# Graph network with edge-count matrices, norms, attention and routed experts

A Trainium2 kernel in raw Bass, and a series of changes to it. Each change is traced through the code, then its result is given.

The kernel builds a dense matrix of edge counts between 2560 padded nodes and then uses it in aggregation and attention; normalisation and routed-expert phases stand beside these, each phase with its own engine queues and semaphores. `phase_counts` handles 20 destination tiles: VectorE builds one-hot rows, TensorE sums their products in PSUM, and ScalarE copies the sums into one half of the double buffer `count_row`. TensorE transposes each tile in five blocks, ScalarE copies the halved result to `high` (fp16) and `count_turn` (fp32), gpsimd subtracts them into `low`, and the sync queue stores `count_row`, `high` and `low` to DRAM. Counting semaphores order the queues, several of them started above zero so that the first trip passes. `phase_gather` reads the stored tiles back block by block, and adds the `low` part in a `Fori` loop whose end is `m.has_low`.

## The inputs

The reference program's inputs, by name, type and shape:

~~~text
x: float32 [2500, 256]
src: int32 [80000]
dst: int32 [80000]
L0_gnn_W_l: float32 [256, 256]
L0_gnn_W_r: float32 [256, 256]
L0_gnn_b_r: float32 [256]
L0_ffn_Wr: float32 [256, 8]
L0_ffn_br: float32 [8]
L0_ffn_W1: float32 [8, 256, 512]
L0_ffn_b1: float32 [8, 512]
L0_ffn_W2: float32 [8, 512, 256]
L0_ffn_b2: float32 [8, 256]
L0_ffn_gamma: float32 [256]
L0_ffn_beta: float32 [256]
L1_gnn_W: float32 [256, 256]
L1_gnn_b: float32 [256]
L1_gnn_gamma: float32 [256]
L1_gnn_beta: float32 [256]
L1_ffn_router_w1: float32 [256, 128]
L1_ffn_router_b1: float32 [128]
L1_ffn_router_w2: float32 [128, 6]
L1_ffn_router_b2: float32 [6]
L1_ffn_expert_w1: float32 [6, 256, 256]
L1_ffn_expert_b1: float32 [6, 256]
L1_ffn_expert_w2: float32 [6, 256, 256]
L1_ffn_expert_b2: float32 [6, 256]
L1_ffn_expert_w3: float32 [6, 256, 256]
L1_ffn_expert_b3: float32 [6, 256]
L2_gnn_W1: float32 [256, 1024]
L2_gnn_b1: float32 [1024]
L2_gnn_W2: float32 [1024, 256]
L2_gnn_b2: float32 [256]
L2_ffn_gamma: float32 [256]
L2_ffn_beta: float32 [256]
L2_ffn_Wr: float32 [256, 8]
L2_ffn_br: float32 [8]
L2_ffn_W1: float32 [8, 256, 512]
L2_ffn_b1: float32 [8, 512]
L2_ffn_W2: float32 [8, 512, 256]
L2_ffn_b2: float32 [8, 256]
L3_gnn_W: float32 [256, 64]
L3_gnn_Wl: float32 [4, 64]
L3_gnn_Wr: float32 [4, 64]
L3_gnn_b: float32 [64]
L3_ffn_Wr: float32 [256, 8]
L3_ffn_br: float32 [8]
L3_ffn_W1: float32 [8, 256, 256]
L3_ffn_b1: float32 [8, 256]
L3_ffn_g1: float32 [8, 256]
L3_ffn_be1: float32 [8, 256]
L3_ffn_m1: float32 [8, 256]
L3_ffn_v1: float32 [8, 256]
L3_ffn_W2: float32 [8, 256, 256]
L3_ffn_b2: float32 [8, 256]
L3_ffn_g2: float32 [8, 256]
L3_ffn_be2: float32 [8, 256]
L3_ffn_m2: float32 [8, 256]
L3_ffn_v2: float32 [8, 256]
L3_ffn_Wo: float32 [8, 256, 256]
L3_ffn_bo: float32 [8, 256]
~~~

## The kernel

This version passes the check below. Parts that the changes do not touch are left out, as marked.

~~~python
from contextlib import ExitStack
import concourse.bass as bass
from concourse import mybir
F32 = mybir.dt.float32
F16 = mybir.dt.float16
I32 = mybir.dt.int32
ALU = mybir.AluOpType
ACT = mybir.ActivationFunctionType
AX = mybir.AxisListType
P = 128
N = 2500
D = 256
DK = D // P
NT = -(-N // P)
NP = NT * P
BLK = 512
NB = NP // BLK
TB = BLK // P
E = 80000
GC = 5
NG = E // (GC * P)
HALF = NP // 2
FH = 512
EXACT16 = 2048.0
Y_SCALE = 2048.0
AGG_SCALE = 2.0 / Y_SCALE
EPS = 1e-5
EXP_TOP = 88.7
BIG = 3.0e38
ds = bass.ds
class Steps:
    def __init__(self, eng, sem, base=0):
        self.eng, self.sem, self.n = eng, sem, base
# ... lines 34 to 41 left out
def rows(ap):
    return ap.rearrange("(k p) n -> p k n", p=P)
def per_partition(ap):
    return ap.rearrange("(k p) -> p k", p=P)
def phase_setup(nc, m, x, src, dst):
    sem = nc.alloc_semaphore
# ... lines 48 to 51 left out
    with (
        nc.sbuf_tensor("edge_i", [P, 2, GC * P], I32) as edge_i,
        nc.sbuf_tensor("edge_f", [P, 2, GC * P], F32) as edge_f,
        nc.sbuf_tensor("bounds", [P, 2, NT], F32) as bounds,
        nc.sbuf_tensor("tile_low", [P, 2], F32) as tile_low,
        nc.sbuf_tensor("group_no", [P, 2, NG], F32) as group_no,
        nc.sbuf_tensor("bounds_row", [P, 2, NG], F32) as bounds_row,
        nc.sbuf_tensor("touch", [P, 3, NG], F32) as touch,
        nc.sbuf_tensor("ends", [P, 4], F32) as ends,
        nc.psum_tensor("turn_ps", [P, 4, 4, P], F32) as ps,
        nc.Block() as block,
    ):
        @block.sync
        def _(sp):
            sp.dma_start(edge_i[0:NG, 0, :], src.rearrange("(p e) -> p e", p=NG)).then_inc(edges_in, 16)
            sp.dma_start(edge_i[0:NG, 1, :], dst.rearrange("(p e) -> p e", p=NG)).then_inc(edges_in, 16)
            sp.dma_start(m.x[:, 0:full, :], x[0:full * P, :].rearrange("(t p) d -> p t d", p=P)).then_inc(main_in, 16)
            sp.wait_ge(tail_zeroed, 1)
            sp.dma_start(m.x[0:N - full * P, full, :], x[full * P:N, :]).then_inc(tail_in, 16)
            sp.wait_ge(main_in, 16)
            sp.wait_ge(tail_in, 16)
        @block.gpsimd
        def _(pool):
            own = Steps(pool, made)
            pool.memset(m.x[:, full, :], 0.0).then_inc(tail_zeroed, 1)
            own.step(pool.memset(m.ones[:, :], 1.0))
            own.join(pool.memset(m.ident[:, :], 0.0))
            own.join(pool.affine_select(out=m.ident[:, :], in_=m.ident[:, :], compare_op=ALU.not_equal, fill=1.0,
                                        base=0, pattern=[[-1, P]], channel_multiplier=1))
            pool.tensor_scalar(m.half16[:, :], m.ident[:, :], 0.5, None, ALU.mult)
            own.step(pool.iota(m.src_no[:, :], pattern=[[1, NP]], base=-HALF, channel_multiplier=0,
                               allow_small_or_imprecise_dtypes=True))
            own.step(pool.iota(m.expert_no[:, :, :], pattern=[[0, NT], [1, 8]], base=-8, channel_multiplier=0,
                               allow_small_or_imprecise_dtypes=True))
            own.step(pool.iota(m.part_no[:, :], pattern=[[0, 1]], base=0, channel_multiplier=1,
                               allow_small_or_imprecise_dtypes=True))
            own.step(pool.iota(tile_low[:, 0:1], pattern=[[0, 1]], base=0, channel_multiplier=P,
                               allow_small_or_imprecise_dtypes=True))
            own.step(pool.iota(tile_low[:, 1:2], pattern=[[0, 1]], base=P, channel_multiplier=P,
                               allow_small_or_imprecise_dtypes=True))
            own.step(pool.iota(group_no[:, 0, :], pattern=[[1, NG]], base=-NG, channel_multiplier=0,
                               allow_small_or_imprecise_dtypes=True))
            own.step(pool.iota(group_no[:, 1, :], pattern=[[1, NG]], base=1, channel_multiplier=0,
                               allow_small_or_imprecise_dtypes=True))
        @block.vector
# ... lines 97 to 125 left out
        def _(pe):
            pe.wait_ge(made, 3)
            pe.wait_ge(dve_own, 2)
            for i in range(2):
                for k in range(GC):
                    n = i * GC + k
                    pe.transpose(ps[:, n // 4, n % 4, 0:NG], edge_f[0:NG, i, k * P:(k + 1) * P],
                                 m.ident[0:NG, 0:NG]).then_inc(turned, 1)
            pe.wait_ge(dve_own, 5)
            for i in range(2):
                pe.transpose(ps[0:NT, 3, i, 0:NG], bounds[0:NG, i, :], m.ident[0:NG, 0:NG]).then_inc(turned_rng, 1)
            pe.wait_ge(dve_own, 15 + 10)
            for i in range(2):
                pe.transpose(ps[0:1, 3, 2 + i, 0:NT], ends[0:NT, 2 + i:3 + i], m.ident[0:NT, 0:NT]).then_inc(turned_row, 1)
def phase_counts(nc, m):
    sem = nc.alloc_semaphore
    built, slot_free, summed = sem("onehots_built"), sem("onehots_used"), sem("counts_summed")
    row_out, turned, turned_out = sem("counts_copied"), sem("counts_turned"), sem("turned_copied")
    row_stored = [sem(f"counts_stored{u}") for u in range(2)]
    high_stored, low_stored = sem("high_stored"), sem("low_stored")
    low_done, moved = sem("low_done"), sem("dst_moved")
    with (
        nc.sbuf_tensor("hot_dst", [P, GC, P], F16) as hot_dst,
        nc.sbuf_tensor("hot_src", [P, GC, NP], F16) as hot_src,
        nc.sbuf_tensor("count_row", [P, 2, NP], F32) as count_row,
        nc.sbuf_tensor("count_turn", [P, NT, P], F32) as count_turn,
        nc.sbuf_tensor("turn_high", [P, NT, P], F16) as high,
        nc.sbuf_tensor("turn_low", [P, NT, P], F16) as low,
        nc.psum_tensor("count_ps", [P, NB, BLK], F32) as acc,
        nc.psum_tensor("cturn_ps", [P, 3, TB, P], F32) as tps,
        nc.Block() as block,
    ):
        dst_no = m.src_no[:, HALF:HALF + P]
        @block.vector
        def _(dve):
            used = dve.alloc_register("groups_built")
            dve.reg_mov(used, 0)
            with dve.Fori(0, NT) as t:
                first = dve.value_load(m.ranges[0:1, 0, ds(t, 1)], min_val=0, max_val=NG - 1)
                last = dve.value_load(m.ranges[0:1, 1, ds(t, 1)], min_val=1, max_val=NG)
                with dve.Fori(first, last) as g:
                    n = dve.snap(used)
                    for j in range(GC):
                        dve.wait_ge(slot_free, n * GC + (j + 1))
                        dve.tensor_scalar(hot_dst[:, j, :], dst_no, m.dst_col[:, ds(g * GC + j, 1)], None, ALU.is_equal)
                        dve.tensor_scalar(hot_src[:, j, :], m.src_no[:, :], m.src_col[:, ds(g * GC + j, 1)], None,
                                          ALU.is_equal).then_inc(built, 1)
                    dve.reg_add(used, used, 1)
                dve.wait_ge(built, dve.snap(used) * GC)
                dve.tensor_scalar(m.dst_col[:, :], m.dst_col[:, :], -float(P), None, ALU.add).then_inc(moved, 1)
                dve.wait_ge(moved, t + 1)
        @block.tensor
        def _(pe):
            used = pe.alloc_register("groups_used")
            pe.reg_mov(used, 0)
            pe.sem_inc(slot_free, GC)
            def sums(t):
                pe.wait_ge(row_out, t + 1)
                for b in range(NB):
                    pe.matmul(acc[:, b, :], m.zeros16[:, :], m.src_no[:, b * BLK:(b + 1) * BLK],
                              start=True, stop=False, skip_group_check=True)
                first = pe.value_load(m.ranges[0:1, 0, ds(t, 1)], min_val=0, max_val=NG - 1)
                last = pe.value_load(m.ranges[0:1, 1, ds(t, 1)], min_val=1, max_val=NG)
                with pe.Fori(first, last):
                    n = pe.snap(used)
                    for j in range(GC):
                        pe.wait_ge(built, n * GC + (j + 1))
                        for b in range(NB):
                            mm = pe.matmul(acc[:, b, :], hot_dst[:, j, :], hot_src[:, j, b * BLK:(b + 1) * BLK],
                                           start=False, stop=False, skip_group_check=True)
                        mm.then_inc(slot_free, 1)
                    pe.reg_add(used, used, 1)
                for b in range(NB):
                    mm = pe.matmul(acc[:, b, 0:2], m.zeros16[:, :], m.src_no[:, 0:2],
                                   start=False, stop=True, skip_group_check=True)
                mm.then_inc(summed, 1)
            def turn(t, u):
                pe.wait_ge(row_out, t + 2)
                for b in range(NB):
                    pe.wait_ge(turned_out, t * NB + max(1, b - 1))
                    for q in range(TB):
                        s = b * TB + q
                        mm = pe.transpose(tps[:, b % 3, q, :], count_row[:, u, s * P:(s + 1) * P], m.ident[:, :])
                    mm.then_inc(turned, 1)
            sums(0)
            with pe.Fori(0, NT // 2 - 1) as i:
                sums(i * 2 + 1)
                turn(i * 2, 0)
                sums(i * 2 + 2)
                turn(i * 2 + 1, 1)
            sums(NT - 1)
            turn(NT - 2, 0)
            turn(NT - 1, 1)
        @block.scalar
        def _(act):
            act.sem_inc(row_out, 1)
            act.sem_inc(turned_out, 1)
            def copy_row(t, u, stored):
                if stored is not None:
                    act.wait_ge(row_stored[u], stored)
                act.wait_ge(summed, t + 1)
                act.activation(count_row[:, u, :], acc[:, :, :].rearrange("p b n -> p (b n)"), ACT.Copy,
                               accum_out=m.deg[:, ds(t, 1)]).then_inc(row_out, 1)
            def copy_turned(t):
                act.wait_ge(high_stored, t * 16 + 16)
                act.wait_ge(low_done, t + 1)
                for b in range(NB):
                    act.wait_ge(turned, t * NB + (b + 1))
                    act.activation(high[:, b * TB:(b + 1) * TB, :], tps[:, b % 3, :, :], ACT.Copy, scale=0.5)
                    act.activation(count_turn[:, b * TB:(b + 1) * TB, :], tps[:, b % 3, :, :], ACT.Copy,
                                   scale=0.5).then_inc(turned_out, 1)
            copy_row(0, 0, None)
            with act.Fori(0, NT // 2 - 1) as i:
                copy_row(i * 2 + 1, 1, i * 16 + 16)
                copy_turned(i * 2)
                copy_row(i * 2 + 2, 0, i * 16 + 16)
                copy_turned(i * 2 + 1)
            copy_row(NT - 1, 1, NT // 2 * 16)
            copy_turned(NT - 2)
            copy_turned(NT - 1)
        @block.gpsimd
        def _(pool):
            pool.sem_inc(low_done, 1)
            with pool.Fori(0, NT) as t:
                pool.wait_ge(turned_out, (t + 1) * NB + 1)
                pool.wait_ge(low_stored, t * 16 + 16)
                pool.tensor_tensor(low[:, :, :], count_turn[:, :, :], high[:, :, :], ALU.subtract).then_inc(low_done, 1)
        @block.sync
        def _(sp):
            def pair(tiles):
                return tiles.rearrange("(a u) p n -> a u p n", u=2)
            sp.sem_inc(row_stored[1], 16)
            sp.sem_inc(high_stored, 16)
            sp.sem_inc(low_stored, 16)
            with sp.Fori(0, NT // 2) as i:
                for u in range(2):
                    t = i * 2 + u
                    sp.wait_ge(row_out, t + 2)
                    sp.dma_start(pair(m.A)[ds(i, 1), u, :, :].rearrange("a p n -> (a p) n"), count_row[:, u, :]).then_inc(row_stored[u], 16)
                    sp.wait_ge(turned_out, (t + 1) * NB + 1)
                    sp.dma_start(pair(m.AT_high)[ds(i, 1), u, :, :].rearrange("a p n -> (a p) n"),
                                 high[:, :, :].rearrange("p s n -> p (s n)")).then_inc(high_stored, 16)
                    sp.wait_ge(low_done, t + 2)
                    sp.dma_start(pair(m.AT_low)[ds(i, 1), u, :, :].rearrange("a p n -> (a p) n"),
                                 low[:, :, :].rearrange("p s n -> p (s n)")).then_inc(low_stored, 16)
            sp.wait_ge(row_stored[0], NT // 2 * 16)
            sp.wait_ge(row_stored[1], NT // 2 * 16 + 16)
            sp.wait_ge(high_stored, NT * 16 + 16)
            sp.wait_ge(low_stored, NT * 16 + 16)
def stats_steps(own, dve, st, mean, var, tmp):
    own.step(dve.tensor_tensor(mean, st[:, :, 1], st[:, :, 4], ALU.add))
    own.step(dve.tensor_tensor(tmp, st[:, :, 1], st[:, :, 4], ALU.subtract))
    own.join(dve.tensor_tensor(var, st[:, :, 2], st[:, :, 5], ALU.add))
    own.step(dve.tensor_scalar(mean, mean, 0.5, None, ALU.mult))
    own.step(dve.tensor_scalar(var, var, 1.0 / D, EPS, ALU.mult, ALU.add))
    own.join(dve.tensor_tensor(tmp, tmp, tmp, ALU.mult))
    own.join(dve.scalar_tensor_tensor(var, tmp, 0.25, var, ALU.mult, ALU.add))
def phase_norm(nc, m, name, src, out, outT=None, gamma=None, beta=None, scale=None, finish=None):
    sem = nc.alloc_semaphore
    dve_own, want_root, root, ready = (sem(f"{name}_{s}") for s in ("dve", "want_root", "root", "ready"))
    turned, turned_out, affine_in = (sem(f"{name}_{s}") for s in ("turned", "turned_out", "affine_in"))
    with (
        nc.sbuf_tensor(f"{name}_st", [P, NT, 6], F32) as st,
        nc.sbuf_tensor(f"{name}_mean", [P, NT], F32) as mean,
        nc.sbuf_tensor(f"{name}_var", [P, NT], F32) as var,
        nc.sbuf_tensor(f"{name}_tmp", [P, NT], F32) as tmp,
        nc.sbuf_tensor(f"{name}_gb", [P, 2, D], F32) as gb,
        nc.psum_tensor(f"{name}_ps", [P, 4, TB, P], F32) as ps,
        nc.Block() as block,
    ):
        @block.sync
        def _(sp):
            if gamma is not None:
                sp.dma_start(gb[:, 0, :], gamma.partition_broadcast(P)).then_inc(affine_in, 16)
                sp.dma_start(gb[:, 1, :], beta.partition_broadcast(P)).then_inc(affine_in, 16)
        @block.vector
        def _(dve):
            own = Steps(dve, dve_own)
            with dve.Fori(0, NT) as t:
                dve.bn_stats(st[:, ds(t, 1), :].rearrange("p a s -> p (a s)"),
                             src[:, ds(t, 1), :].rearrange("p a d -> p (a d)")).then_inc(dve_own, 1)
            own.n = NT
            dve.wait_ge(dve_own, NT)
# ... lines 309 to 314 left out
            for t in range(NT):
# ... lines 316 to 331 left out
                last.then_inc(ready, 1)
            if scale is not None:
                dve.wait_ge(turned, NB * DK)
                for t in range(NT):
                    dve.tensor_scalar(out[:, t, :], out[:, t, :], scale[:, t:t + 1], None, ALU.mult)
        @block.scalar
        def _(act):
            act.wait_ge(want_root, 1)
            act.activation(var[:, :], var[:, :], ACT.Sqrt).then_inc(root, 1)
            if outT is not None:
                for b in range(NB):
                    for k in range(DK):
                        n = b * DK + k
                        act.wait_ge(turned, n + 1)
                        act.activation(outT[:, k, b * BLK:(b + 1) * BLK],
                                       ps[:, n % 4, :, :].rearrange("p q n -> p (q n)"), ACT.Copy).then_inc(turned_out, 1)
        @block.tensor
        def _(pe):
            if outT is not None:
                for b in range(NB):
                    pe.wait_ge(ready, (b + 1) * TB)
                    for k in range(DK):
                        n = b * DK + k
                        if n >= 4:
                            pe.wait_ge(turned_out, n - 3)
                        for q in range(TB):
                            mm = pe.transpose(ps[:, n % 4, q, :], out[:, b * TB + q, k * P:(k + 1) * P], m.ident[:, :])
                        mm.then_inc(turned, 1)
def phase_degrees(nc, m):
# ... lines 361 to 363 left out
    with (
        nc.sbuf_tensor("deg_t", [P, 4, NT], F32) as t4,
        nc.sbuf_tensor("deg_diag", [P, 2, TB, P], F32) as dg,
        nc.sbuf_tensor("deg_top", [P, 2], F32) as top,
        nc.psum_tensor("deg_ps", [P, 2, BLK], F32) as ps,
        nc.psum_tensor("deg_top_ps", [P, BLK], F32) as top_ps,
        nc.Block() as block,
    ):
        @block.vector
        def _(dve):
            own = Steps(dve, dve_own)
            own.step(dve.tensor_scalar(t4[:, 0, :], m.deg[:, :], 1.0, None, ALU.max))
            own.step(dve.tensor_scalar(t4[:, 1, :], m.deg[:, :], 1.0, None, ALU.add))
            own.step(dve.tensor_scalar(t4[:, 2, :], m.deg[:, :], 1e-12, None, ALU.max))
            own.join(dve.tensor_scalar(t4[:, 3, :], m.deg[:, :], 0.0, None, ALU.is_gt))
            own.step(dve.reciprocal(m.inv_count[:, :], t4[:, 0, :]))
            dve.wait_ge(root, 1)
            own.step(dve.reciprocal(m.dinv_loop[:, :], t4[:, 1, :]))
            own.join(dve.reciprocal(t4[:, 2, :], t4[:, 2, :]))
            own.join(dve.tensor_tensor(m.dinv[:, :], t4[:, 2, :], t4[:, 3, :], ALU.mult))
            dve.tensor_reduce(top[:, 0:1], m.deg[:, :], AX.X, ALU.max).then_inc(topped, 1)
            dve.wait_ge(top_turned, 1)
            own.join(dve.tensor_reduce(top[0:1, 1:2], top_ps[0:1, 0:P], AX.X, ALU.max))
            own.join(dve.tensor_scalar(m.has_low[0:1, 0:1], top[0:1, 1:2], EXACT16, None, ALU.is_gt))
            for b in range(NB):
                if b >= 2:
                    dve.wait_ge(spread, b - 1)
                for q in range(TB):
                    t = b * TB + q
                    ins = dve.tensor_scalar(dg[:, b % 2, q, :], m.ident[:, :], m.dinv[:, t:t + 1], None, ALU.mult)
                ins.then_inc(diag, 1)
        @block.scalar
        def _(act):
            act.wait_ge(dve_own, 4)
            act.activation(t4[:, 1:3, :], t4[:, 1:3, :], ACT.Sqrt).then_inc(root, 1)
            for b in range(NB):
                act.wait_ge(spread, b + 1)
                act.activation(m.dinv_row[:, b * BLK:(b + 1) * BLK], ps[:, b % 2, :], ACT.Copy).then_inc(copied, 1)
        @block.tensor
        def _(pe):
            pe.wait_ge(topped, 1)
            pe.transpose(top_ps[0:1, 0:P], top[:, 0:1], m.ident[:, :]).then_inc(top_turned, 1)
            for b in range(NB):
                pe.wait_ge(diag, b + 1)
                if b >= 2:
                    pe.wait_ge(copied, b - 1)
                pe.matmul(ps[:, b % 2, :], m.ones[:, :], dg[:, b % 2, :, :].rearrange("p q n -> p (q n)"),
                          start=True, stop=True).then_inc(spread, 1)
def phase_transpose_weights(nc, m, mats):
    sem = nc.alloc_semaphore
    loaded, turned, copied = (sem(f"wturn_{s}") for s in ("loaded", "turned", "copied"))
    with (
        nc.sbuf_tensor("wturn_in", [P, len(mats), DK, D], F32) as w_in,
        nc.psum_tensor("wturn_ps", [P, 2, DK, D], F32) as ps,
# ... lines 418 to 420 left out
        def _(sp):
            for i, (w, _o) in enumerate(mats):
                sp.dma_start(w_in[:, i, :, :], rows(w)).then_inc(loaded, 16)
        @block.tensor
        def _(pe):
            pe.wait_ge(loaded, 16 * len(mats))
            for i in range(len(mats)):
                if i >= 2:
                    pe.wait_ge(copied, i - 1)
                for ko in range(DK):
                    for ki in range(DK):
                        mm = pe.transpose(ps[:, i % 2, ki, ko * P:(ko + 1) * P], w_in[:, i, ko, ki * P:(ki + 1) * P],
                                          m.ident[:, :])
                mm.then_inc(turned, 1)
        @block.vector
        def _(dve):
            for i, (_w, out_sb) in enumerate(mats):
                dve.wait_ge(turned, i + 1)
                dve.tensor_copy(out_sb[:, :, :], ps[:, i % 2, :, :]).then_inc(copied, 1)
def phase_gather(nc, m, name, y, kind, w=None, w_self=None, bias=None):
# ... lines 441 to 445 left out
    with (
        nc.sbuf_tensor(f"{name}_at", [P, 2, TB, NT, P], F16) as at,
        nc.sbuf_tensor(f"{name}_at_low", [P, TB, NT, P], F16) as at_low,
        nc.sbuf_tensor(f"{name}_y", [P, 2, NT, D], F16) as y2,
        nc.sbuf_tensor(f"{name}_agg", [P, DK, BLK], F32) as agg,
        nc.sbuf_tensor(f"{name}_self", [P, DK, BLK], F32) as own_x,
        nc.sbuf_tensor(f"{name}_bias", [P, D], F32) as bias_sb,
        nc.psum_tensor(f"{name}_ps", [P, DK, BLK], F32) as ps,
        nc.psum_tensor(f"{name}_lin", [P, TB, D], F32) as lin,
        nc.psum_tensor(f"{name}_lin2", [P, TB, D], F32) as lin2,
        nc.Block() as block,
    ):
        @block.sync
        def _(sp):
            if bias is not None:
                sp.dma_start(bias_sb[:, :], bias.partition_broadcast(P)).then_inc(bias_in, 16)
            for b in range(NB):
                if b >= 2:
                    sp.wait_ge(agg_mm, b - 1)
                sp.dma_start(at[:, b % 2, :, :, :].rearrange("p q s n -> p q (s n)"),
                             m.AT_high[b * TB:(b + 1) * TB, :, :].rearrange("t p n -> p t n")).then_inc(at_in[b % 2], 16)
                with sp.Fori(0, sp.value_load(m.has_low[0:1, 0:1], min_val=0, max_val=1)):
                    if b:
                        sp.wait_ge(low_used, b)
                    sp.dma_start(at_low[:, :, :, :].rearrange("p q s n -> p q (s n)"),
                                 m.AT_low[b * TB:(b + 1) * TB, :, :].rearrange("t p n -> p t n")).then_inc(low_in, 16)
        @block.tensor
        def _(pe):
            for b in range(NB):
                pe.wait_ge(at_in[b % 2], 16 * (b // 2 + 1))
                if b:
                    pe.wait_ge(agg_out, b)
                last = [(NT - 1, 1)]
                for k in range(DK):
                    for s in range(NT):
                        if b == 0:
                            pe.wait_ge(y_low, s // TB + 1)
                        for part in range(2):
                            if (s, part) not in last:
                                pe.matmul(ps[:, k, :], y2[:, part, s, k * P:(k + 1) * P], at[:, b % 2, :, s, :],
                                          start=(s == 0 and part == 0), stop=False, skip_group_check=True)
                    if kind == "loop":
                        for q in range(TB):
                            for part in range(2):
                                pe.matmul(ps[:, k, q * P:(q + 1) * P], y2[:, part, b * TB + q, k * P:(k + 1) * P],
                                          m.half16[:, :], start=False, stop=False, skip_group_check=True)
                with pe.Fori(0, pe.value_load(m.has_low[0:1, 0:1], min_val=0, max_val=1)):
                    pe.wait_ge(low_in, 16 * (b + 1))
                    for k in range(DK):
                        for s in range(NT):
                            for part in range(2):
                                mm = pe.matmul(ps[:, k, :], y2[:, part, s, k * P:(k + 1) * P], at_low[:, :, s, :],
                                               start=False, stop=False, skip_group_check=True)
                    mm.then_inc(low_used, 1)
                for k in range(DK):
                    for s, part in last:
                        mm = pe.matmul(ps[:, k, :], y2[:, part, s, k * P:(k + 1) * P], at[:, b % 2, :, s, :],
                                       start=False, stop=True, skip_group_check=True)
                mm.then_inc(agg_mm, 1)
                if kind == "keep":
                    continue
                pe.wait_ge(lin_out, b)
                if kind == "mean":
                    pe.wait_ge(selfed, b + 1)
                    for q in range(TB):
# ... lines 511 to 520 left out
        def _(act):
            for c in range(NB):
                act.activation(y2[:, 0, c * TB:(c + 1) * TB, :], y[:, c * TB:(c + 1) * TB, :], ACT.Copy,
                               scale=Y_SCALE).then_inc(y_high, 1)
            if kind == "keep":
                return
            for b in range(NB):
                act.wait_ge(lin_mm, b)
                if kind == "mean":
                    act.activation(own_x[:, :, :], m.xT[:, :, b * BLK:(b + 1) * BLK], ACT.Copy).then_inc(selfed, 1)
                act.wait_ge(agg_mm, b + 1)
                act.activation(agg[:, :, :], ps[:, :, :], ACT.Copy, scale=AGG_SCALE).then_inc(agg_out, 1)
        @block.vector
        def _(dve):
# ... lines 535 to 561 left out
def softmax_steps(own, dve, exp, lg, top, tmp, T, EX):
    def wide(a):
        return a.unsqueeze(2).to_broadcast([P, T, EX])
    own.join(dve.tensor_reduce(top, lg, AX.X, ALU.max))
    own.join(dve.tensor_tensor(lg, lg, wide(top), ALU.subtract))
# ... lines 567 to 570 left out
def top2_steps(own, dve, exp, lg, s, no, wd, T, EX):
    def wide(a):
        return a.unsqueeze(2).to_broadcast([P, T, EX])
    def pick(vals, top, at, hot):
        own.join(dve.tensor_reduce(top, vals, AX.X, ALU.max))
# ... lines 576 to 590 left out
def phase_route(nc, m, name, kind, EX, wr, br, bout, dest, base, wr1=None, br1=None):
    sem = nc.alloc_semaphore
    T = 1 if kind == "mean" else NT
# ... lines 594 to 596 left out
    KR = 1 if kind == "mlp" else DK
    s = Mem()
    with ExitStack() as ctx:
        sb = lambda n, shape, dt=F32: ctx.enter_context(nc.sbuf_tensor(f"{name}_{n}", shape, dt))
# ... lines 601 to 613 left out
        psl = ctx.enter_context(nc.psum_tensor(f"{name}_psl", [P, NT, EX], F32))
        psh = ctx.enter_context(nc.psum_tensor(f"{name}_psh", [P, 2, BLK], F32))
        pst = ctx.enter_context(nc.psum_tensor(f"{name}_pst", [P, 2, TB, P], F32))
        psm = ctx.enter_context(nc.psum_tensor(f"{name}_psm", [P, 2, BLK], F32))
# ... lines 618 to 621 left out
        def _(sp):
            sp.dma_start(wr_sb[:, :, :], rows(wr)).then_inc(loaded, 16)
            sp.dma_start(br_sb[:, :], br.partition_broadcast(P)).then_inc(loaded, 16)
            sp.dma_start(bo_sb[0:EX, :], bout).then_inc(loaded, 16)
            if kind == "mlp":
                sp.dma_start(w1_sb[:, :, :], rows(wr1)).then_inc(loaded, 16)
                sp.dma_start(b1_sb[:, :], per_partition(br1), allow_slow_non_contiguous=True).then_inc(loaded, 16)
# ... lines 629 to 667 left out
        def _(act):
            if kind == "mlp":
                act.wait_ge(loaded, 16 * nload)
                for b in range(NB):
                    act.wait_ge(pe_hid, b + 1)
                    act.activation(hid[:, b * BLK:(b + 1) * BLK], psh[:, b % 2, :], ACT.Relu,
                                   bias=b1_sb[:, 0:1]).then_inc(act_hid, 1)
            exps = {"mean": [lg, lg, s.d], "mlp": [lg, s.d], "top": [s.d], "dense": [lg]}[kind]
            for i, what in enumerate(exps):
                ap = what if what is s.d else lg[:, :, :]
                act.wait_ge(want_exp, i + 1)
                act.activation(ap, ap, ACT.Exp).then_inc(exped, 1)
            for b in range(NB):
                act.wait_ge(pe_own, 1 + b + 1)
                act.activation(wT[0:EX, b * TB:(b + 1) * TB, :], pst[0:EX, b % 2, :, :], ACT.Copy).then_inc(w_turned, 1)
        @block.vector
        def _(dve):
# ... lines 685 to 690 left out
            L = lg[:, :, :]
# ... lines 692 to 731 left out
def phase_experts(nc, m, name, EX, func, widths, mats, biases, dest, weight=None, picked=False, bn=None):
    sem = nc.alloc_semaphore
    NH = len(widths)
    FT = [w // P for w in widths]
    KT = [DK] + FT
    NL = NH + 1
    YC, HC = TB + 1, FT[-1] + 1
# ... lines 739 to 746 left out
    with ExitStack() as ctx:
        sb = lambda n, shape, dt=F32: ctx.enter_context(nc.sbuf_tensor(f"{name}_{n}", shape, dt))
# ... lines 749 to 752 left out
        if bn is not None:
            v_rows = [sb(f"vr{i}", [EX * FT[i], 5, P]) for i in range(NH)]
            v_sb = [sb(f"v{i}", [P, 5, EX * FT[i]]) for i in range(NH)]
            kept = [nc.dram_tensor(f"{name}_kept{i}", (P, 2, EX * FT[i]), F32, kind="Internal").ap() for i in range(NH)]
        h_ps = [ctx.enter_context(nc.psum_tensor(f"{name}_hps{i}", [P, FT[i], BLK], F32)) for i in range(NH)]
        y_ps = ctx.enter_context(nc.psum_tensor(f"{name}_yps", [P, TB, BLK], F32))
# ... lines 759 to 761 left out
        def load_pair(eng, e2):
            for u in range(2):
# ... lines 764 to 777 left out
                for i in range(NH):
                    if bn is None:
                        eng.dma_start(b_sb[i][:, u, 0, :], biases[i](e), allow_slow_non_contiguous=True).then_inc(w_in[u], 16)
                    else:
                        eng.dma_start(b_sb[i][:, u, :, :], kept[i][:, :, ds(e * FT[i], FT[i])]).then_inc(w_in[u], 16)
        @block.sync
        def _(sp):
            if picked:
                return
            if bn is not None:
                for i in range(NH):
                    for j, v in enumerate((biases[i],) + bn[i]):
                        sp.dma_start(v_rows[i][:, j, :], v.rearrange("e (f p) -> (e f) p", p=P)).then_inc(bn_in, 16)
                sp.wait_ge(bn_dve, 3)
                for i in range(NH):
                    sp.dma_start(kept[i], v_sb[i][:, 0:2, :]).then_inc(bn_kept, 16)
                sp.wait_ge(bn_kept, 16 * NH)
            load_pair(sp, 0)
            if pairs > 1:
                with sp.Fori(1, pairs) as e2:
                    load_pair(sp, e2)
        @block.gpsimd
        def _(pool):
            if picked:
                load_pair(pool, 0)
        @block.tensor
        def _(pe):
# ... lines 805 to 825 left out
            def last(e2, v):
# ... lines 827 to 829 left out
                for q in range(TB):
# ... lines 831 to 834 left out
                    mm.then_inc(y_mm, 1)
            def pair(e2, more):
                for v in range(per_pair):
                    if NH == 2:
                        layer1(e2, v)
                    if v + 1 < per_pair:
                        layer0(e2, v + 1)
                    elif more:
                        layer0(e2 + 1, 0)
                    last(e2, v)
            if bn is not None:
                pe.wait_ge(bn_in, 16 * 5 * NH)
                for i in range(NH):
                    R = EX * FT[i]
# ... lines 849 to 855 left out
            if pairs > 1:
                with pe.Fori(0, pairs - 1) as e2:
                    pair(e2, True)
            pair(pairs - 1, False)
        @block.scalar
        def _(act):
            for i in range(NH):
                act.sem_inc(h_act[i], FT[i])
            if bn is not None:
                act.wait_ge(bn_dve, 2)
                for i in range(NH):
                    act.activation(v_sb[i][:, 4, :], v_sb[i][:, 4, :], ACT.Sqrt).then_inc(bn_root, 1)
            def hidden(i, e2, v):
                u, b = v // NB, v % NB
                n = e2 * per_pair + v
                if i == NH - 1:
                    act.wait_ge(y_mm, n * TB + (YC - TB))
                else:
                    act.wait_ge(h_mm[i + 1], n * FT[i + 1] + (HC - FT[i + 1]))
                if b == 0:
                    act.wait_ge(w_in[u], (e2 + 1) * (16 * nload))
                for f in range(FT[i]):
                    act.wait_ge(h_mm[i], n * FT[i] + (f + 1 + (HC if i else 0)))
                    bias = b_sb[i][:, u, 0, f:f + 1]
                    scale = 1.0 if bn is None else b_sb[i][:, u, 1, f:f + 1]
                    act.activation(h_sb[i][:, b % 3, f, :], h_ps[i][:, f, :], func, bias=bias,
                                   scale=scale).then_inc(h_act[i], 1)
            def pair(e2, more):
                for v in range(per_pair):
                    if NH == 2:
                        hidden(1, e2, v)
                    if v + 1 < per_pair:
                        hidden(0, e2, v + 1)
                    elif more:
                        hidden(0, e2 + 1, 0)
            hidden(0, 0, 0)
            if pairs > 1:
                with act.Fori(0, pairs - 1) as e2:
                    pair(e2, True)
            pair(pairs - 1, False)
        @block.vector
        def _(dve):
            dve.sem_inc(y_add, TB)
            own = Steps(dve, sem(f"{name}_dve"))
            if bn is not None:
                dve.wait_ge(bn_root, 5 * NH)
                for i in range(NH):
                    R = EX * FT[i]
# ... lines 904 to 916 left out
                dve.sem_inc(bn_dve, 1)
            def pair(e2):
                for v in range(per_pair):
                    u, b = v // NB, v % NB
                    n = e2 * per_pair + v
                    for q in range(TB):
                        t = b * TB + q
                        dve.wait_ge(y_mm, n * TB + (q + 1 + YC))
                        if picked:
                            w = m.pair_w[:, u:u + 1]
                        elif weight is None:
                            w = m.ones[:, 0:1]
                        else:
                            w = weight[:, t, ds(e2 * 2 + u, 1)]
                        dve.scalar_tensor_tensor(dest[:, t, :], y_ps[:, q, 0:D], w, dest[:, t, :], ALU.mult,
                                                 ALU.add).then_inc(y_add, 1)
            if pairs > 1:
                with dve.Fori(0, pairs) as e2:
                    pair(e2)
            else:
                pair(0)
def phase_add_row(nc, m, name, row):
    sem = nc.alloc_semaphore
    row_in = sem(f"{name}_in")
    with nc.sbuf_tensor(f"{name}_row", [P, D], F32) as r, nc.Block() as block:
        @block.sync
        def _(sp):
            sp.dma_start(r[:, :], row.partition_broadcast(P)).then_inc(row_in, 16)
        @block.vector
        def _(dve):
            dve.wait_ge(row_in, 16)
            dve.tensor_tensor(m.x[:, :, :], m.x[:, :, :], r[:, :].unsqueeze(1).to_broadcast([P, NT, D]), ALU.add)
def phase_attention(nc, m, W, Wl, Wr, b):
    H, DO = 4, 64
    DA = DO + 1
    QN = NT // 4
# ... lines 953 to 958 left out
    with ExitStack() as ctx:
        def sb(n, shape, dt=F32):
            return ctx.enter_context(nc.sbuf_tensor(f"att_{n}", shape, dt))
# ... lines 962 to 973 left out
        S = m.xn[:, 0:4 * H, :].rearrange("p (a h c) d -> p a h (c d)", a=2, h=H)
# ... lines 975 to 979 left out
        ps = ctx.enter_context(nc.psum_tensor("att_ps", [P, 8, BLK], F32))
        with nc.Block() as block:
            @block.sync
            def _(sp):
                sp.dma_start(w_sb[:, :, :], rows(W)).then_inc(w_in, 16)
                for i, w in enumerate((Wl, Wr)):
                    sp.dma_start(wlr[:, i, :], w.rearrange("h d -> d h"), allow_slow_non_contiguous=True).then_inc(w_in, 16)
                sp.dma_start(bias[:, :], b.partition_broadcast(P)).then_inc(w_in, 16)
# ... lines 988 to 1013 left out
            def _(act):
                for c in range(NB):
                    act.wait_ge(xl_mm, c + 1)
                    act.activation(xlT[:, c * BLK:(c + 1) * BLK], ps[0:DO, c % 2, :], ACT.Copy).then_inc(xl_out, 1)
                for h in range(H):
                    for c in range(NB):
                        act.wait_ge(el_mm, h * NB + c + 1)
                        act.activation(G_src[:, h, c * BLK:(c + 1) * BLK], ps[:, 6 + (h * NB + c) % 2, :],
                                       ACT.Copy).then_inc(el_out, 1)
                for i, v in enumerate((G_dst[:, :, :], F_dst[:, :, :], F_src[:, :, :])):
                    act.wait_ge(ask, i + 1)
                    act.activation(v, v, ACT.Exp).then_inc(told, 1)
                for h in range(H):
                    act.wait_ge(ask, 4 + h)
                    act.activation(G_src[:, h, :], G_src[:, h, :], ACT.Exp).then_inc(told, 1)
            @block.vector
            def _(dve):
                own = Steps(dve, own_sem)
                def wide(v):
                    return v.unsqueeze(1).to_broadcast([P, NT, H])
                dve.wait_ge(w_in, 64)
                dve.tensor_copy(wl_wide[:, :, :], wlr[:, 0, :].unsqueeze(2).to_broadcast([DO, H, P])).then_inc(wide_done, 1)
# ... lines 1036 to 1054 left out
        with nc.Block() as block:
            @block.sync
            def _(sp):
                with sp.Fori(0, NB) as c:
                    for i in range(4):
                        sp.wait_ge(scored_d, c * NT + (i * QN + 1))
                        sp.wait_ge(scored_p, c * NT + (i * QN + 1))
                        sp.dma_start(a_sb[:, i % 2, :, :],
                                     m.A[i * QN:(i + 1) * QN, :, ds(c * BLK, BLK)].rearrange("t p n -> p t n")
                                     ).then_inc(a_in[i % 2], 16)
            def score(eng, c, s, lo, hi, scored):
# ... lines 1066 to 1070 left out
            HD = 2
# ... lines 1072 to 1114 left out
            @block.gpsimd
            def _(pool):
                pool.sem_inc(scored_p, QN + 1)
                with pool.Fori(0, NB) as c:
                    for s in range(NT):
                        pool.wait_ge(gained, c * (NT * H) + (s * H + (H - HD)))
                        pool.wait_ge(o_mm, c * (NT * H) + (s * H + 1))
                        score(pool, c, s, HD, H, scored_p)
            @block.scalar
            def _(act):
                act.sem_inc(o_out, 1)
                def exps(c):
                    for q in range(TB):
                        act.wait_ge(min_done, c * TB + (q + 1))
                        act.activation(neg[:, :, :], neg[:, :, :], ACT.Exp).then_inc(exp_done, 1)
                def copy(c):
                    act.wait_ge(o_mm, c * (NT * H) + (NT * H + H + 1))
                    act.activation(oT[:, :, :], ps[0:DA, 0:H, :], ACT.Copy).then_inc(o_out, 1)
                copy(0)
                with act.Fori(1, NB) as c:
                    exps(c - 1)
                    copy(c)
                exps(NB - 1)
# ... lines 1138 to 1162 left out
def phase_store(nc, m, out):
    stored = nc.alloc_semaphore("stored")
# ... lines 1165 to 1167 left out
        def _(sp):
            sp.dma_start(out[0:full * P, :].rearrange("(t p) d -> p t d", p=P), m.x[:, 0:full, :]).then_inc(stored, 16)
            sp.dma_start(out[full * P:N, :], m.x[0:N - full * P, full, :]).then_inc(stored, 16)
            sp.wait_ge(stored, 32)
def program(nc, i, out, upto=99):
    m = Mem()
    m.A = nc.dram_tensor("counts", (NT, P, NP), F32, kind="Internal").ap()
    m.AT_high, m.AT_low = (nc.dram_tensor(f"counts_t_{n}", (NT, P, NP), F16, kind="Internal").ap() for n in ("high", "low"))
    with ExitStack() as ctx:
        def sb(name, shape, dt=F32):
            return ctx.enter_context(nc.sbuf_tensor(name, shape, dt))
# ... lines 1179 to 1247 left out
def kernel(**inputs):
# ... lines 1249 to 1254 left out
    for name, value in inputs.items():
        a = _np.ascontiguousarray(value)
        arrays[f"in_{name}"] = a
        views[name] = nc.dram_tensor(f"in_{name}", a.shape, _mybir.dt.from_np(a.dtype), kind="ExternalInput").ap()
    out = nc.dram_tensor("out_x", (N, D), F32, kind="ExternalOutput").ap()
# ... lines 1260 to 1263 left out
~~~

## The check

Each version is built for the chip and then run in the instruction-level simulator with its race detector on. The run must end, and the outputs must be finite and agree with the reference within bounds. A version can fail by a data race (a PSUM bank conflict among them), a semaphore race, a deadlock, NaN or inf, wrong values, a read of memory that it has not written, or a refusal by the build. The simulator fills memory that was never written with NaN and refuses most reads of bytes that still belong to an earlier tile.

## Change 1, to the kernel above

~~~diff
--- before.py
+++ after.py
@@ -257,17 +257,18 @@
             sp.sem_inc(row_stored[1], 16)
             sp.sem_inc(high_stored, 16)
             sp.sem_inc(low_stored, 16)
-            with sp.Fori(0, NT // 2) as i:
+            tile = sp.alloc_register("tile_stored")
+            sp.reg_mov(tile, 0)
+            with sp.Fori(0, NT // 2):
                 for u in range(2):
-                    t = i * 2 + u
-                    sp.wait_ge(row_out, t + 2)
-                    sp.dma_start(pair(m.A)[ds(i, 1), u, :, :].rearrange("a p n -> (a p) n"), count_row[:, u, :]).then_inc(row_stored[u], 16)
-                    sp.wait_ge(turned_out, (t + 1) * NB + 1)
-                    sp.dma_start(pair(m.AT_high)[ds(i, 1), u, :, :].rearrange("a p n -> (a p) n"),
+                    t = sp.snap(tile)
+                    sp.wait_ge(low_done, t + 2)
+                    sp.dma_start(m.A[ds(t, 1), :, :].rearrange("a p n -> (a p) n"), count_row[:, u, :]).then_inc(row_stored[u], 16)
+                    sp.dma_start(m.AT_high[ds(t, 1), :, :].rearrange("a p n -> (a p) n"),
                                  high[:, :, :].rearrange("p s n -> p (s n)")).then_inc(high_stored, 16)
-                    sp.wait_ge(low_done, t + 2)
-                    sp.dma_start(pair(m.AT_low)[ds(i, 1), u, :, :].rearrange("a p n -> (a p) n"),
+                    sp.dma_start(m.AT_low[ds(t, 1), :, :].rearrange("a p n -> (a p) n"),
                                  low[:, :, :].rearrange("p s n -> p (s n)")).then_inc(low_stored, 16)
+                    sp.reg_add(tile, tile, 1)
             sp.wait_ge(row_stored[0], NT // 2 * 16)
             sp.wait_ge(row_stored[1], NT // 2 * 16 + 16)
             sp.wait_ge(high_stored, NT * 16 + 16)
~~~

The sync queue of `phase_counts` now indexes all three stores by a register `tile` and waits only on `low_done` before them. Two things are to be checked: whether `low_done` at `t + 2` implies that `count_row[:, u, :]` and `high` hold tile t in full, and whether every `row_stored[u]` wait in `copy_row` can be met with the store of `count_row` issued after `low_done`.

`low_done` starts at 1, so `t + 2` marks the end of tile t's subtraction. That subtraction waited for `turned_out` at `(t + 1) * NB + 1`: the starting 1 plus five counted `count_turn` activations per tile. Each `high` activation stands just before a counted one, and the Trainium skill's PSUM page calls the ScalarE queue strict FIFO. Those activations waited for `turned`, raised by `turn`, which waits for `row_out` at `t + 2`, the end of `copy_row` for tile t. Both `count_row[:, u, :]` and `high` therefore hold tile t. `tile` is snapped before `reg_add`, and ten trips of two give t = 0 to 19 with `u` as its parity.

`copy_row(i * 2 + 2, 0, i * 16 + 16)` needs the store of tile 2i, and `copy_row(i * 2 + 1, 1, i * 16 + 16)` that of tile 2i - 1, beyond the starting 16. In both cases the tile's `copy_turned` is earlier on the scalar queue, and its subtraction otherwise needs only the preceding `low` store. The last wait, 160, is 16 plus nine odd-tile stores. Every wait can be met.

Verdict: it passes the check.

Result: the version passed the check.

## Change 2, on top of change 1

~~~diff
--- before.py
+++ after.py
@@ -143,7 +143,7 @@
     row_out, turned, turned_out = sem("counts_copied"), sem("counts_turned"), sem("turned_copied")
     row_stored = [sem(f"counts_stored{u}") for u in range(2)]
     high_stored, low_stored = sem("high_stored"), sem("low_stored")
-    low_done, moved = sem("low_done"), sem("dst_moved")
+    high_done, low_done, moved = sem("high_done"), sem("low_done"), sem("dst_moved")
     with (
         nc.sbuf_tensor("hot_dst", [P, GC, P], F16) as hot_dst,
         nc.sbuf_tensor("hot_src", [P, GC, NP], F16) as hot_src,
@@ -227,13 +227,14 @@
                 act.activation(count_row[:, u, :], acc[:, :, :].rearrange("p b n -> p (b n)"), ACT.Copy,
                                accum_out=m.deg[:, ds(t, 1)]).then_inc(row_out, 1)
             def copy_turned(t):
-                act.wait_ge(high_stored, t * 16 + 16)
                 act.wait_ge(low_done, t + 1)
                 for b in range(NB):
                     act.wait_ge(turned, t * NB + (b + 1))
-                    act.activation(high[:, b * TB:(b + 1) * TB, :], tps[:, b % 3, :, :], ACT.Copy, scale=0.5)
                     act.activation(count_turn[:, b * TB:(b + 1) * TB, :], tps[:, b % 3, :, :], ACT.Copy,
                                    scale=0.5).then_inc(turned_out, 1)
+                act.wait_ge(turned_out, (t + 1) * NB + 1)
+                act.wait_ge(high_stored, t * 16 + 16)
+                act.activation(high[:, :, :], count_turn[:, :, :], ACT.Copy).then_inc(high_done, 1)
             copy_row(0, 0, None)
             with act.Fori(0, NT // 2 - 1) as i:
                 copy_row(i * 2 + 1, 1, i * 16 + 16)
@@ -247,13 +248,11 @@
         def _(pool):
             pool.sem_inc(low_done, 1)
             with pool.Fori(0, NT) as t:
-                pool.wait_ge(turned_out, (t + 1) * NB + 1)
+                pool.wait_ge(high_done, t + 1)
                 pool.wait_ge(low_stored, t * 16 + 16)
                 pool.tensor_tensor(low[:, :, :], count_turn[:, :, :], high[:, :, :], ALU.subtract).then_inc(low_done, 1)
         @block.sync
         def _(sp):
-            def pair(tiles):
-                return tiles.rearrange("(a u) p n -> a u p n", u=2)
             sp.sem_inc(row_stored[1], 16)
             sp.sem_inc(high_stored, 16)
             sp.sem_inc(low_stored, 16)
@@ -465,7 +464,7 @@
                     sp.wait_ge(agg_mm, b - 1)
                 sp.dma_start(at[:, b % 2, :, :, :].rearrange("p q s n -> p q (s n)"),
                              m.AT_high[b * TB:(b + 1) * TB, :, :].rearrange("t p n -> p t n")).then_inc(at_in[b % 2], 16)
-                with sp.Fori(0, sp.value_load(m.has_low[0:1, 0:1], min_val=0, max_val=1)):
+                with sp.If(sp.value_load(m.has_low[0:1, 0:1], min_val=0, max_val=1) > 0):
                     if b:
                         sp.wait_ge(low_used, b)
                     sp.dma_start(at_low[:, :, :, :].rearrange("p q s n -> p q (s n)"),
@@ -490,7 +489,7 @@
                             for part in range(2):
                                 pe.matmul(ps[:, k, q * P:(q + 1) * P], y2[:, part, b * TB + q, k * P:(k + 1) * P],
                                           m.half16[:, :], start=False, stop=False, skip_group_check=True)
-                with pe.Fori(0, pe.value_load(m.has_low[0:1, 0:1], min_val=0, max_val=1)):
+                with pe.If(pe.value_load(m.has_low[0:1, 0:1], min_val=0, max_val=1) > 0):
                     pe.wait_ge(low_in, 16 * (b + 1))
                     for k in range(DK):
                         for s in range(NT):
~~~

`copy_turned` now fills `high` by one activation from `count_turn` and signals `high_done`, and two loops on `m.has_low` in `phase_gather` become `If` blocks. Two things are to be checked: whether `high` is rewritten only after the store and the subtraction of the previous tile have read it, and whether both `If` blocks run exactly when `m.has_low` is 1, keeping `low_in` and `low_used` in step.

`copy_turned(t)` begins with `act.wait_ge(low_done, t + 1)`; from a start of 1, that value needs the subtractions of tiles 0 to t - 1 to be complete. Before it writes `high`, it waits for `high_stored` at `t * 16 + 16`, the starting 16 plus t whole stores. Store t cannot contribute early, since it waits for `low_done` at `t + 2`, and that subtraction waits for `high_done` at `t + 1`, raised by this very activation. Both readers of the previous `high` have finished. The wait for `turned_out` at `(t + 1) * NB + 1` is met by five activations already issued, so `count_turn` is whole when it is read.

`m.has_low` is written by `ALU.is_gt` and loaded with bounds 0 and 1, so `If(v > 0)` runs its body exactly when the word is 1. Both queues load the same word. When it is 1, block b adds 16 to `low_in` against a wait for `16 * (b + 1)`, and 1 to `low_used` against the wait for `b + 1` in block b + 1; when it is 0, neither queue touches either semaphore.

Verdict: it passes the check.

Result: the version passed the check.

## Change 3, on top of change 2

~~~diff
--- before.py
+++ after.py
@@ -248,7 +248,7 @@
         def _(pool):
             pool.sem_inc(low_done, 1)
             with pool.Fori(0, NT) as t:
-                pool.wait_ge(high_done, t + 1)
+                pool.wait_ge(turned_out, (t + 1) * NB + 1)
                 pool.wait_ge(low_stored, t * 16 + 16)
                 pool.tensor_tensor(low[:, :, :], count_turn[:, :, :], high[:, :, :], ALU.subtract).then_inc(low_done, 1)
         @block.sync
~~~

The gpsimd queue of `phase_counts` now waits on `turned_out` instead of `high_done` before it subtracts `high` from `count_turn`. Two things are to be checked: whether the activation that writes `high` for tile t has completed before `tensor_tensor` reads it, and whether `low_done` at `t + 2` still tells the sync queue that `high` is ready for its store to `m.AT_high`.

`turned_out` starts at 1 and gains one for each of the five `count_turn` activations of a tile, so it reaches `(t + 1) * NB + 1` when the last of them completes. In `copy_turned` the activation that writes `high` stands behind a wait for exactly that value, and its own completion is counted only on `high_done`. The gpsimd wait on `turned_out` is thus met no later than the moment when that activation is merely allowed to start. The other gpsimd wait, `low_stored` at `t * 16 + 16`, concerns earlier `low` stores and is met by the starting 16 when t = 0. The Trainium skill's architecture page says that the engines run in parallel and synchronise only through semaphores, so `tensor_tensor` can read `high` before or during its write.

`low_done` rises when that subtraction ends, so `t + 2` no longer implies a finished `high`, and the store to `m.AT_high` is exposed as well. The subtraction is met first, because the sync queue waits for its end. The unordered read of `high` against its write is a data race, which would harm a chip too.

Verdict: it fails with a data race.

Result: the version failed with a data race.

~~~text
RaceCondition: Single-core race (core 0)
READ(turn_high) without proper synchronization with prior op WRITE(turn_high) which is Activation instruction #8, but this READ is only synchronized with Activation instructions through #7.
Prior Instruction I-839 : ACT Activation wait:S[high_stored]>=R[Activation_tmp_836] out=[dt.float16@turn_high_set:[[2560, 128], [1, 2560]]] in=[dt.float32@count_turn_set:[[2560, 128], [1, 2560]], 0, 1, 0] func=ActivationFunctionType.Copy  update:S[high_done]++1
Current Instruction I-932 :  PL TensorTensor wait:S[low_stored]>=R[Pool_tmp_929] out=[dt.float16@turn_low_set:[[2560, 128], [1, 2560]]] in=[dt.float32@count_turn_set:[[2560, 128], [1, 2560]], dt.float16@turn_high_set:[[2560, 128], [1, 2560]]] op=AluOpType.subtract  update:S[low_done]++1
~~~

## Change 4, on top of change 2

~~~diff
--- before.py
+++ after.py
@@ -227,6 +227,7 @@
                 act.activation(count_row[:, u, :], acc[:, :, :].rearrange("p b n -> p (b n)"), ACT.Copy,
                                accum_out=m.deg[:, ds(t, 1)]).then_inc(row_out, 1)
             def copy_turned(t):
+                act.wait_ge(high_stored, t * 16 + 16)
                 act.wait_ge(low_done, t + 1)
                 for b in range(NB):
                     act.wait_ge(turned, t * NB + (b + 1))
~~~

`copy_turned` now also waits on `high_stored` at its start, with the same value as the wait before it writes `high`. Two things are to be checked: whether the store that raises `high_stored` to `t * 16 + 16` can finish without anything the scalar queue issues after the new wait, and whether `count_turn` is overwritten only once the subtraction of the previous tile has read it.

The store that brings `high_stored` to `t * 16 + 16` is that of tile t - 1; for t = 0 the starting 16 already meets the wait. The sync queue issues it once `low_done` is `t + 1`, after a store of `count_row` that has no further wait. That `low_done` value comes from the subtraction of tile t - 1, which waits for `high_done` at `t` and for `low_stored` at `(t - 1) * 16 + 16`. The first is raised by the last activation of `copy_turned` for tile t - 1, earlier on the scalar queue; the second needs only the `low` store of tile t - 2, earlier on the sync queue. Nothing behind the new wait is needed, so the scalar queue gets past it.

`act.wait_ge(low_done, t + 1)` still stands before the block loop. From a start of 1, it is met only when subtractions 0 to t - 1 are complete, so `count_turn` has been read by gpsimd. The activation that copied it into `high` finished earlier still, since that subtraction waited for its `high_done`. The five new copies overwrite nothing that is still needed.

Verdict: it passes the check.

Result: the version passed the check.
